# A change to a kernel

A Trainium2 kernel in raw Bass. Each change is traced through the code before it is run; then its result is given, and at the end why.

## The inputs

From the reference program:

~~~python
kernel_name = 'mk_prb_d1_jaxref_r8_6b6292'
~~~

The reference program's inputs, by name, type and shape:

~~~text
L0_attn_x: float32 [1, 1024, 256]
L0_attn_Wq: float32 [256, 2048]
L0_attn_Wk: float32 [256, 2048]
L0_attn_Wv: float32 [256, 2048]
L0_attn_Wproj: float32 [2048, 256]
L0_attn_q_rms_w: float32 [128]
L0_attn_k_rms_w: float32 [128]
L0_attn_subln_w: float32 [128]
L0_ffn_weight: float8_e4m3fn [256, 256]
L0_ffn_weight_scale: float32 []
L0_ffn_input_scale: bfloat16 []
~~~

## The kernel

This version passes the check below. Parts that the changes do not touch are left out, as marked.

~~~python
import numpy as np
import concourse.bass as bass
from concourse import mybir
from contextlib import ExitStack
def build_block(nc, x, wq, wk, wv, wproj, q_w, k_w, sub_w, ffn_w, ffn_ws, ffn_xs, out):
    f32, f32r, bf16 = mybir.dt.float32, mybir.dt.float32r, mybir.dt.bfloat16
    i32, u8 = mybir.dt.int32, mybir.dt.uint8
    ALU, ACT, AX = mybir.AluOpType, mybir.ActivationFunctionType, mybir.AxisListType
    P = 128
    T, C = x.shape[0], x.shape[1]
    D = q_w.shape[0]
    H = wq.shape[1] // D
    NT = T // P
    KT = C // P
    NPAIR = NT // 2
    EPS = 1e-5
# ... lines 17 to 34 stand in the diff
        if isinstance(h, int) and h == 0:
            return NPAIR + MISC_FIRST.index(job) + 1
        base = NPAIR + len(MISC_FIRST) + (h - 1) * len(MISC)
        if isinstance(h, int) and h == H - 1:
            return base + MISC_LAST.index(job) + 1
        if isinstance(h, int) and h == H:
            return base - len(MISC) + len(MISC_LAST) + MISC_TAIL.index(job) + 1
        return base + MISC.index(job) + 1
    def past(eng, sem, count):
        if not isinstance(count, int) or count > 0:
            eng.wait_ge(sem, count)
    ctx = ExitStack()
    with ctx:
        def sb(name, shape, dt=f32):
            return ctx.enter_context(nc.sbuf_tensor(name, shape, dt))
        def pb(name, shape, dt=f32):
            return ctx.enter_context(nc.psum_tensor(name, shape, dt))
        def sem(name):
# ... lines 53 to 59 stand in the diff
        acc = sb("acc", [P, NT, C])
        xT_hi = sb("xT_hi", [P, KT, T], f32r)
        xT_lo = sb("xT_lo", [P, KT, T], f32r)
        w_raw = sb("w_raw", [P, 2, KT, 3 * D])
        w_hi = sb("w_hi", [P, 2, KT, 3 * D], f32r)
        w_lo = sb("w_lo", [P, 2, KT, 3 * D], f32r)
# ... lines 66 to 68 left out
        stage = sb("stage", [P, 2, 2, 3 * D])
        squares = sb("squares", [P, 2, 2 * D])
        qk_ms = sb("qk_ms", [P, 2, 4])
        qk_r = sb("qk_r", [P, 2, 4])
        qk_n = sb("qk_n", [P, 2, 2, 2, D])
# ... lines 74 to 77 left out
        v_hi = sb("v_hi", [P, 2, NT, D], f32r)
        v_lo = sb("v_lo", [P, 2, NT, D], f32r)
# ... lines 80 to 82 left out
        row_sum = sb("row_sum", [P, 2, 2, 4])
        pT_hi = [sb(f"pT_hi{g}", [P, GROUPS[g][0] + 1, 4 * P], f32r) for g in range(2)]
        pT_lo = [sb(f"pT_lo{g}", [P, GROUPS[g][0] + 1, 4 * P], f32r) for g in range(2)]
# ... lines 86 to 93 stand in the diff
        mean_var = sb("mean_var", [P, NT, 2])
        rstd = sb("rstd", [P, NT])
        xs_b = sb("xs_b", [P, 1], bf16)
# ... lines 97 to 103 left out
        score_big = pb("score_big", [P, 1024])
# ... lines 105 to 107 left out
        qkv_ps = pb("qkv_ps", [P, 512])
        misc = pb("misc", [P, 512])
# ... lines 110 to 116 left out
        const_ready = sem("const_ready")
# ... lines 118 to 127 left out
        w8T_read = sem("w8T_read")
# ... lines 129 to 136 left out
        qkv_ready = sem("qkv_ready")
        qkv_read = sem("qkv_read")
# ... lines 139 to 153 left out
        scores_masked = sem("scores_masked")
        probs_ready = sem("probs_ready")
        pT_ready = sem("pT_ready")
        pT_hi_done = sem("pT_hi_done")
        pT_split = sem("pT_split")
        yT_ready = sem("yT_ready")
# ... lines 160 to 166 stand in the diff
        misc_read = sem("misc_read")
        stored = sem("stored")
        block = ctx.enter_context(nc.Block())
        wq_v = wq.rearrange("(k p) (h d) -> p k h d", p=P, d=D)
        wk_v = wk.rearrange("(k p) (h d) -> p k h d", p=P, d=D)
        wv_v = wv.rearrange("(k p) (h d) -> p k h d", p=P, d=D)
# ... lines 173 to 175 left out
        def over_heads(eng, body):
            body(0, 0, None, 0)
            body(1, 1, 0, 1)
            with eng.Fori(1, H // 2 - 1) as pair:
                body(pair * 2, 0, pair, None)
                body(pair * 2 + 1, 1, None, pair + 1)
            body(H - 2, 0, NT - 1, None)
            body(H - 1, 1, None, None)
        def scale_qk(eng, h, k):
            eng.tensor_tensor(
                qk_n[:, k % 2], stage_of(h, k)[:, :, 0:2 * D].rearrange("p t (a d) -> p t a d", d=D),
                qk_r[:, k % 2, :].rearrange("p (t a) -> p t a", a=2).unsqueeze(3).broadcast_to([P, 2, 2, D]),
                ALU.mult).then_inc(qk_normed, 1)
        w8T_ps = misc[:, :].bitcast(bf16)
        WARM_UP = 24
        KEEP_WARM = 10
        def qkv_bank(h, k):
            return yT_ps if isinstance(h, int) and k % 2 and (h == 0 or h == 1 and k <= 5) else qkv_ps
        def xT_bank(n):
            return (pT_ps[0][:, :], pT_ps[1][:, :], misc[:, :], score_small[:, :])[n]
        def first_ps(k):
            return (misc[:, :], score_small[:, :], score_big[:, 0:4 * P], score_big[:, 4 * P:8 * P])[k]
        def stage_of(h, k):
            if isinstance(h, int) and h == 0 and k >= 2:
                room = bias[:, 1, :] if k == 2 else probs[:, 1, :]
                return room[:, 0:6 * D].rearrange("p (t n) -> p t n", t=2)
            return stage[:, k % 2]
        def squares_of(h, k):
            if isinstance(h, int) and h == 0 and k % 2:
                return y_sq[:, 0, :].rearrange("p (t n) -> p t n", t=2)
            return squares[:, :, :]
# ... lines 207 to 218 stand in the diff
            return isinstance(h, int) and h == H - 1
        def score_at(i):
            w = (i + 1) * P
            if i < 4:
                return score_small, 0, [(0, w)]
            if w == 640:
                return score_big, 128, [(0, 384), (384, 640)]
            return score_big, 0, [(0, 512), (512, w)]
        @block.sync
        def _(sp):
# ... lines 229 to 231 left out
            def load_w(h, par):
                for n, w in enumerate((wq_v, wk_v, wv_v)):
                    sp.dma_start(w_raw[:, par, :, n * D:(n + 1) * D], w[:, :, h, :]).then_inc(w_loaded[par], 16)
# ... lines 235 to 239 left out
            def head(h, par, tile, after):
                if not (isinstance(h, int) and h + 2 >= H):
                    sp.wait_ge(w_split, h + 1)
                    load_w(h + 2, par)
                if not is_last(h):
                    past(sp, wp_split, h)
                    load_wp(h + 1, 1 - par)
            over_heads(sp, head)
            for g in range(2):
                for n, i in enumerate(GROUPS[g]):
                    if n % 2 == 0:
                        sp.wait_ge(misc_read, misc_done(H, f"proj{g}{'ab'[n // 2]}"))
# ... lines 252 to 254 left out
        def _(pool):
# ... lines 256 to 260 left out
            def then_x(ins, t, step):
                ins.then_inc(x_stepped, 1)
                pool.wait_ge(x_stepped, t * 3 + step)
                pool.nop(nofuse=True)
            pool.memset(minus_half[:, :], -0.5)
            link(pool.memset(ident[:, :], 0.0))
            pool.affine_select(out=ident[:, :], in_=ident[:, :], compare_op=ALU.not_equal, fill=1.0, base=0,
# ... lines 268 to 274 stand in the diff
                           allow_small_or_imprecise_dtypes=True))
            pool.affine_select(out=dist[:, :], in_=dist[:, :], compare_op=ALU.is_ge, fill=BIG, base=T - P,
                               pattern=[[-1, T]], channel_multiplier=1).then_inc(const_ready, 1)
# ... lines 278 to 281 left out
            def split_w(h, par):
                pool.wait_ge(w_loaded[par], 48 * (h // 2 + 1) if isinstance(h, int) else (h - par) * 24 + 48)
                past(pool, qkv_ready, (h - 1) * NT)
                pool.nop(nofuse=True)
                pool.tensor_copy(w_hi[:, par], w_raw[:, par]).then_inc(w_hi_done, 1)
                pool.wait_ge(w_hi_done, h + 1)
                pool.tensor_tensor(w_lo[:, par], w_raw[:, par], w_hi[:, par].bitcast(f32),
                                   ALU.subtract).then_inc(w_split, 1)
            def split_wp(h, par):
                pool.wait_ge(wp_loaded[par], 16 * (h // 2 + 1) if isinstance(h, int) else (h - par) * 8 + 16)
                past(pool, proj_ready, (h - 1) * 4)
                pool.nop(nofuse=True)
                pool.tensor_scalar(wp_raw[:, par], wp_raw[:, par], q_col[:, 3:4], None,
                                   ALU.mult).then_inc(wp_scaled, 1)
                pool.wait_ge(wp_scaled, h + 1)
                pool.nop(nofuse=True)
                pool.tensor_copy(wp_hi[:, par], wp_raw[:, par]).then_inc(wp_hi_done, 1)
                pool.wait_ge(wp_hi_done, h + 1)
                pool.tensor_tensor(wp_lo[:, par], wp_raw[:, par], wp_hi[:, par].bitcast(f32),
                                   ALU.subtract).then_inc(wp_split, 1)
            def norm_qk(h, k):
                n = NPAIR * h + k
                pool.wait_ge(qk_meansq, n + 1)
                pool.tensor_tensor(qk_r[:, k % 2, :], qk_ms[:, k % 2, :], minus_half[:, 0:4],
                                   ALU.pow).then_inc(qk_r_ready, 1)
                if isinstance(h, int) and h == 0:
                    return
                pool.wait_ge(qk_r_ready, n + 1)
                past(pool, qkT_ready, n - 1)
                scale_qk(pool, h, k)
            def split_v(h, par, k):
                n = NPAIR * h + k
                pool.wait_ge(qkv_read, 2 * n + 2)
                past(pool, yT_ready, 2 * (h - 1))
                pool.nop(nofuse=True)
                v = stage_of(h, k)[:, :, 2 * D:3 * D]
                pool.tensor_copy(v_hi[:, par, 2 * k:2 * k + 2, :], v).then_inc(v_hi_done, 1)
                pool.wait_ge(v_hi_done, n + 1)
                pool.nop(nofuse=True)
                pool.tensor_tensor(v_lo[:, par, 2 * k:2 * k + 2, :], v, v_hi[:, par, 2 * k:2 * k + 2, :].bitcast(f32),
                                   ALU.subtract).then_inc(v_split, 1)
            def clip_x(t):
                tokens = slice(t * P, (t + 1) * P) if isinstance(t, int) else bass.ds(t * P, P)
                flat = x_u[:, :].rearrange("p (k t) -> p k t", t=P)
                then_x(pool.tensor_tensor(flat, xT_hi[:, :, tokens].bitcast(f32), xT_lo[:, :, tokens].bitcast(f32), ALU.add), t, 1)
                then_x(pool.tensor_scalar(x_u[:, :], x_u[:, :], ffn_s[:, 1:2], 1.0, ALU.mult, ALU.mult), t, 2)
                pool.tensor_scalar(x_u[:, :], x_u[:, :], E4M3_MAX, -E4M3_MAX, ALU.min, ALU.max).then_inc(x_clipped, 1)
            def round_x(t):
                pool.wait_ge(x_step_ready, t + 1)
                past(pool, ffn_ready, t)
                pool.nop(nofuse=True)
# ... lines 333 to 341 stand in the diff
            norm_qk(0, 0)
            norm_qk(0, 1)
            split_v(0, 0, 0)
            norm_qk(0, 2)
            norm_qk(0, 3)
            for k in (1, 2, 3):
                split_v(0, 0, k)
            pool.wait_ge(small_loaded, 80)
# ... lines 350 to 378 stand in the diff
                pe.matmul(dst, a_hi, b_hi, start=start, stop=False)
                pe.matmul(dst, a_hi, b_lo, start=False, stop=False)
                return pe.matmul(dst, a_lo, b_hi, start=False, stop=stop)
            def bank_free(h, job):
                if isinstance(h, int) and h < 0:
                    return
                tail = isinstance(h, int) and h == H
                jobs = MISC_TAIL if tail else MISC_LAST if is_last(h) else MISC
                if isinstance(h, int) and h == 0:
                    jobs = MISC_FIRST
                bank = bank_of(h, job)
# ... lines 390 to 404 stand in the diff
                    before = "qkT3" if isinstance(h, int) and h <= 1 else "proj1b"
                    pe.wait_ge(misc_read, misc_done(h - 1, before))
            def project(h, par, k):
                if k == 0:
                    pe.wait_ge(w_split, h + 1)
# ... lines 410 to 417 stand in the diff
                                   start=kt == 0, stop=kt == KT - 1)
                last.then_inc(qkv_ready, 1)
            def transpose_qk(h, par, k, now):
                bank_free(now, f"qkT{k}")
                pe.wait_ge(qk_normed, NPAIR * h + k + 1)
                ps = first_ps(k) if isinstance(now, int) and now < 0 else job_ps(0, f"qkT{k}")
                for a in range(2):
                    for t in range(2):
                        last = pe.transpose(ps[:, (2 * a + t) * P:(2 * a + t + 1) * P],
                                            qk_n[:, k % 2, t, a, :], ident[:, :])
                last.then_inc(qkT_ready, 1)
            def score(h, par, s):
                i, n = ORDER[s], NT * h + s
                if s == 0:
                    pe.wait_ge(misc_read, misc_done(h - 1, "qkT3"))
                past(pe, scores_masked, n - 1)
# ... lines 434 to 438 left out
            def transpose_probs(h, s):
                pe.wait_ge(probs_ready, NT * h + s + 1)
                for k, (a, b) in enumerate(CHUNKS[s]):
                    c = CPH * h + CHUNK0[s] + k
                    ps = pT_ps[(CHUNK0[s] + k) % 2]
                    past(pe, pT_split, c - 1)
                    for j in range(a, b):
                        last = pe.transpose(ps[:, (j - a) * P:(j - a + 1) * P],
                                            probs[:, s % 2, j * P:(j + 1) * P], ident[:, :])
                    last.then_inc(pT_ready, 1)
            def attend(h, par, g, half):
                nj = GROUPS[g][0] + 1
                weight = [sum(i >= j for i in GROUPS[g]) for j in range(nj)]
                cut = next(j for j in range(nj + 1) if 2 * sum(weight[:j]) >= sum(weight))
                if half == 0:
# ... lines 454 to 476 stand in the diff
                    pe.wait_ge(w8T_read, 1)
                if half == 0:
                    pe.wait_ge(y_split, 2 * h + g + 1)
                    pe.wait_ge(wp_split, h + 1)
                for r in (2 * half, 2 * half + 1):
                    at = (slice(None), g, slice(r * P, (r + 1) * P))
                    last = product(job_ps(h + 1, f"proj{g}{'ab'[half]}")[:, (r % 2) * C:(r % 2 + 1) * C], yT_hi[at], yT_lo[at],
                                   wp_hi[:, par], wp_lo[:, par])
                last.then_inc(proj_ready, 1)
            pe.wait_ge(const_ready, 2)
            def warm(count):
                for _ in range(count):
                    pe.matmul(score_big[:, 0:4 * P], ident_b[:, :], ident_b[:, :].unsqueeze(1).broadcast_to([P, 4, P]),
                              start=True, stop=True)
            warm(WARM_UP)
            def transpose_x(n):
                half, kt = n // KT, n % KT
                pe.wait_ge(xn_ready, 4 * half + 4)
                for t in range(4):
                    last = pe.transpose(xT_bank(n)[:, t * P:(t + 1) * P],
                                        bias_xn(4 * half + t)[:, kt * P:(kt + 1) * P], ident[:, :])
# ... lines 498 to 517 left out
            def transpose_w8():
                pe.wait_ge(wb_ready, 1)
                pe.wait_ge(misc_read, misc_done(0, "qkT3"))
# ... lines 521 to 531 left out
            def head(h, par, tile, after):
                first, last = isinstance(h, int) and h == 0, is_last(h)
                for s in range(NT):
                    if s == 2 and not last and not first:
# ... lines 536 to 538 left out
                    elif not last:
                        score(h + 1, 1 - par, 0)
                    if s == 0:
                        if not last and not first:
# ... lines 543 to 550 stand in the diff
                            attend(h - 1, 1 - par, 1, 1)
                    if s == 3 and tile is not None:
                        ffn(h, tile)
# ... lines 554 to 569 stand in the diff
                            transpose_qk(h + 1, 1 - par, 2, h)
                    if s == 6:
                        if not last:
                            transpose_qk(h + 1, 1 - par, 3, h)
                        attend(h, par, 0, 1)
                        if not first:
# ... lines 576 to 578 left out
                    transpose_probs(h, s)
                    if s == 7 and first:
                        transpose_w8()
# ... lines 582 to 593 stand in the diff
        def _(act):
            def copy_qkv(h, k):
                n, pair = NT * h + k, NPAIR * h + k // 2
# ... lines 597 to 601 left out
                act.activation(stage_of(h, k // 2)[:, k % 2, :], qkv_bank(h, k)[:, 0:3 * D], ACT.Copy).then_inc(qkv_read, 1)
            def square_qk(h, k):
                n = NPAIR * h + k
                act.wait_ge(qkv_read, 2 * n + 2)
                past(act, qk_meansq, n - (1 if isinstance(h, int) and h == 0 else 0))
                act.activation(squares_of(h, k), stage_of(h, k)[:, :, 0:2 * D], ACT.Square).then_inc(qk_squared, 1)
            def qk_hi(h, par, k):
                ps = first_ps(k) if isinstance(h, int) and h == 0 else job_ps(0, f"qkT{k}")
                act.wait_ge(qkT_ready, NPAIR * h + k + 1)
                at = slice(2 * k * P, (2 * k + 2) * P)
                act.activation(qT_hi[:, par, at], ps[:, 0:2 * P], ACT.Copy, scale=q_col[:, 2:3])
                act.activation(kT_hi[:, par, at], ps[:, 2 * P:4 * P], ACT.Copy).then_inc(qkT_hi_done, 1)
            def exps(h, par, s):
                i, n = ORDER[s], NT * h + s
                g, r = RANK[i]
                act.wait_ge(scores_masked, n + 1)
                act.activation(probs[:, s % 2, 0:(i + 1) * P], probs[:, s % 2, 0:(i + 1) * P], ACT.Exp,
                               bias=neg_max[:, par, s:s + 1], scale=-1.0,
                               accum_out=row_sum[:, par, g, r:r + 1]).then_inc(probs_ready, 1)
            def probs_hi(h, s):
                g, r = RANK[ORDER[s]]
                for k, (a, b) in enumerate(CHUNKS[s]):
                    act.wait_ge(pT_ready, CPH * h + CHUNK0[s] + k + 1)
# ... lines 625 to 633 stand in the diff
                if isinstance(h, int) and h == 1:
                    act.wait_ge(v_split, NPAIR)
                act.activation(bias[:, par, :], dist[:, :], ACT.Copy, scale=slopes[:, bass.ds(h, 1)]
# ... lines 637 to 640 left out
            act.dma_start(xs_b[:, :], ffn_xs.broadcast_to([P, 1])).then_inc(small_loaded, 16)
            act.dma_start(ffn_s[:, 2:3], ffn_ws.broadcast_to([P, 1])).then_inc(small_loaded, 16)
# ... lines 643 to 659 left out
            act.wait_ge(const_ready, 3)
            act.wait_ge(wq_col_ready, 1)
            for k in range(NPAIR):
                qk_hi(0, 0, k)
# ... lines 664 to 669 left out
            def head(h, par, tile, after):
                first, last = isinstance(h, int) and h == 0, is_last(h)
                for s in range(NT):
                    if s % 2:
                        exps(h, par, s)
                    if s > 0:
# ... lines 676 to 683 stand in the diff
                        qk_hi(h + 1, 1 - par, 2)
                    if s == 0 and not last and not first:
# ... lines 686 to 702 stand in the diff
                        act.wait_ge(w8T_ready, 1)
                        act.activation(w8T[:, :, :].rearrange("p k o -> p (k o)"), w8T_ps[:, 0:KT * C],
                                       ACT.Copy).then_inc(w8T_read, 1)
# ... lines 706 to 715 stand in the diff
            def link(ins):
                steps[0] += 1
                ins.then_inc(dve_step, 1)
                dve.wait_ge(dve_step, steps[0])
            def mean_squares(h, k):
                n = NPAIR * h + k
                dve.wait_ge(qk_squared, n + 1)
                past(dve, qk_normed, n - 1)
                dve.tensor_reduce(qk_ms[:, k % 2, :], squares_of(h, k).rearrange("p t (a d) -> p (t a) d", d=D),
                                  AX.X, ALU.add).then_inc(qk_summed, 1)
                dve.wait_ge(qk_summed, n + 1)
                dve.tensor_scalar(qk_ms[:, k % 2, :], qk_ms[:, k % 2, :], 1.0 / D, EPS,
                                  ALU.mult, ALU.add).then_inc(qk_meansq, 1)
            def qk_lo(h, par, k):
                ps = first_ps(k) if isinstance(h, int) and h == 0 else job_ps(0, f"qkT{k}")
                dve.wait_ge(qkT_hi_done, NPAIR * h + k + 1)
                at = slice(2 * k * P, (2 * k + 2) * P)
                dve.scalar_tensor_tensor(qT_lo[:, par, at], ps[:, 0:2 * P], q_col[:, 2:3],
                                         qT_hi[:, par, at].bitcast(f32), ALU.mult, ALU.subtract)
                dve.tensor_tensor(kT_lo[:, par, at], ps[:, 2 * P:4 * P], kT_hi[:, par, at].bitcast(f32),
                                  ALU.subtract).then_inc(misc_read, 1)
            def mask(h, par, s):
                i, n = ORDER[s], NT * h + s
# ... lines 739 to 743 left out
                if s == 1 and isinstance(h, int) and h == 0:
                    dve.wait_ge(v_split, NPAIR)
                s2, h2 = (s - 2, h) if s >= 2 else (s - 2 + NT, h - 1)
                past(dve, pT_ready, CPH * h2 + CHUNK0[s2 + 1])
                dve.nop(nofuse=True)
                dve.tensor_tensor_reduce(out=probs[:, s % 2, 0:w], in0=ps[:, at:at + w],
                                         in1=bias[:, par, (NT - 1 - i) * P:(NT - 1 - i) * P + w],
                                         scale=1.0, scalar=3.0e38, op0=ALU.add, op1=ALU.min,
                                         accum_out=neg_max[:, par, s:s + 1]).then_inc(scores_masked, 1)
            def probs_lo(h, s):
                g, r = RANK[ORDER[s]]
                for k, (a, b) in enumerate(CHUNKS[s]):
                    dve.wait_ge(pT_hi_done, CPH * h + CHUNK0[s] + k + 1)
                    dve.tensor_tensor(pT_lo[g][:, a:b, r * P:(r + 1) * P],
                                      pT_ps[(CHUNK0[s] + k) % 2][:, 0:(b - a) * P].rearrange("p (j t) -> p j t", t=P),
                                      pT_hi[g][:, a:b, r * P:(r + 1) * P].bitcast(f32),
                                      ALU.subtract).then_inc(pT_split, 1)
            def y_lo(h, g):
# ... lines 762 to 774 stand in the diff
                for r in (2 * half, 2 * half + 1):
                    t = GROUPS[g][r]
                    last = dve.scalar_tensor_tensor(acc[:, t, :], job_ps(h + 1, f"proj{g}{'ab'[half]}")[:, (r % 2) * C:(r % 2 + 1) * C],
                                                    y_r[:, g, r:r + 1], acc[:, t, :], ALU.mult, ALU.add)
                last.then_inc(misc_read, 1)
# ... lines 780 to 787 left out
            def variances(half):
# ... lines 789 to 792 left out
                dve.tensor_scalar(rstd[:, at], mean_var[:, at, 1], EPS, None, ALU.add).then_inc(var_ready, 1)
            def normed(half):
                dve.wait_ge(rstd_ready, half + 1)
                for t in tiles_of(half):
                    dve.tensor_scalar(bias_xn(t), acc[:, t, :], mean_var[:, t, 0:1], rstd[:, t:t + 1],
                                      ALU.subtract, ALU.mult).then_inc(xn_ready, 1)
            def split_xT(n):
                half, kt = n // KT, n % KT
                at = slice(half * 512, (half + 1) * 512)
# ... lines 802 to 807 stand in the diff
            moments(1)
            variances(1)
            split_xT(0)
            dve.wait_ge(w_hi_done, 1)
            dve.tensor_tensor(w_lo[:, 0], w_raw[:, 0], w_hi[:, 0].bitcast(f32), ALU.subtract).then_inc(w_split, 1)
# ... lines 813 to 815 left out
            dve.scalar_tensor_tensor(q_col[:, 2:3], q_col[:, 0:1], -SCALE, q_col[:, 1:2],
                                     ALU.mult, ALU.mult).then_inc(wq_col_ready, 1)
            split_xT(2)
            split_xT(3)
            def step_of_x(t):
# ... lines 821 to 824 left out
                dve.tensor_scalar(x_m[:, :], x_m[:, :], 2.0 ** -6, 1.5 * 2.0 ** 20, ALU.max,
                                  ALU.mult).then_inc(x_step_ready, 1)
            code, sign, mag = y_sq[:, 0, :].bitcast(i32), y_sq[:, 0, :], y_sq[:, 1, :]
            wide = wb[:, :, :].rearrange("p k i -> p (k i)")
            def decode_w8(s):
                if s == 0:
                    dve.wait_ge(w8_loaded, 16)
                    dve.wait_ge(qk_meansq, NPAIR)
# ... lines 833 to 835 left out
                if s == 2:
                    link(dve.tensor_scalar(sign, code, 128, -2.0, ALU.is_ge, ALU.mult))
                if s == 3:
                    link(dve.tensor_scalar(mag.bitcast(i32), mag.bitcast(i32), 112 << 23, None, ALU.bitwise_or))
                if s == 4:
                    link(dve.tensor_scalar(mag, mag, 256.0, None, ALU.mult))
                if s == 5:
                    link(dve.tensor_scalar(wide, mag, 2.0, -(2.0 ** -6), ALU.mult, ALU.add))
                if s == 6:
                    link(dve.tensor_tensor(mag, mag, wide, ALU.min))
                    dve.scalar_tensor_tensor(wide, sign, 1.0, mag, ALU.add, ALU.mult).then_inc(wb_ready, 1)
            def norm_first(k):
                dve.wait_ge(qk_r_ready, k + 1)
                past(dve, qkT_ready, k - 1)
# ... lines 850 to 856 left out
            qk_lo(0, 0, 0)
            norm_first(2)
            norm_first(3)
            qk_lo(0, 0, 1)
            qk_lo(0, 0, 2)
            qk_lo(0, 0, 3)
            mask(0, 0, 0)
            def add_ffn(t):
                dve.wait_ge(ffn_ready, t + 1)
                rows = acc[:, t, :] if isinstance(t, int) else acc[:, bass.ds(t, 1), :].rearrange("p t c -> p (t c)")
                dve.scalar_tensor_tensor(rows, yT_ps[:, 0:C], ffn_s[:, 3:4], rows, ALU.mult, ALU.add
                                         ).then_inc(ffn_added, 1)
            def head(h, par, tile, after):
                first, last = isinstance(h, int) and h == 0, is_last(h)
                for s in range(NT):
                    if s == 3 and tile is not None:
                        add_ffn(tile)
                    if s in (3, 5) and not last:
# ... lines 875 to 882 stand in the diff
                        y_lo(h, 0)
                        probs_lo(h, NT - 1)
                    if s < NT - 1:
                        mask(h, par, s + 1)
                    elif not last:
                        mask(h + 1, 1 - par, 0)
                    if first:
                        decode_w8(s)
                    if first and s == 4:
                        link(dve.tensor_copy(ffn_s[:, 0:1], xs_b[:, :]))
                        link(dve.reciprocal(ffn_s[:, 1:2], ffn_s[:, 0:1]))
                        dve.tensor_tensor(ffn_s[:, 3:4], ffn_s[:, 0:1], ffn_s[:, 2:3], ALU.mult).then_inc(ffn_scaled, 1)
# ... lines 895 to 908 stand in the diff
                    if s == 3 and not last:
                        mean_squares(h + 1, 2)
                    if s == 2 and not first:
                        y_lo(h - 1, 1)
                    if s == 6 and not first:
# ... lines 914 to 924 stand in the diff
           L0_attn_subln_w, L0_ffn_weight, L0_ffn_weight_scale, L0_ffn_input_scale):
    import concourse.bacc as bacc
    from concourse.bass_utils import run_bass_kernel_spmd
# ... lines 928 to 948 left out
~~~

## The check

Each version is built for the chip and then run in the instruction-level simulator with its race detector on. The run must end, and the outputs must be finite and agree with the reference within bounds. A version can fail by a data race, a semaphore race, a deadlock, NaN or inf, wrong values, a read of memory that it has not written, or a refusal by the build. The simulator fills memory that was never written with NaN and refuses most reads of bytes that still belong to an earlier tile. The race detector takes semaphore waits and drains, with what follows from them, as order. Queue order serves between TensorE's matmuls and transposes, except in the row-tile case below; on another engine it does not order a compute instruction's write after an earlier compute instruction's read, whatever the distance. It also counts as data races, when nothing orders them, two engines on one PSUM bank and 32-partition quadrant, reads included; two matmuls from different row tiles of one tiling mode into one bank and quadrant; and two Pool instructions in which different Q7 cores both read or both write the same 16 partitions, the cores being counted from each operand's start partition. A wait on an engine's compute instruction covers its earlier compute instructions. Most reads of SBUF or PSUM bytes last written under another tensor's name are refused, padding included.

## Change 1, to the kernel above

~~~diff
--- before.py
+++ after.py
@@ -17,18 +17,18 @@
     SCALE = float(D) ** -0.5
     BIG = 1e30
     E4M3_MAX = 448.0
-    ORDER = [7, 3, 6, 2, 5, 1, 4, 0]
+    ORDER = [7, 0, 6, 1, 5, 2, 4, 3]
     GROUPS = [sorted(ORDER[:4], reverse=True), sorted(ORDER[4:], reverse=True)]
     RANK = {i: (g, GROUPS[g].index(i)) for g in range(2) for i in GROUPS[g]}
     CHUNKS = [[(j, min(j + 4, i + 1)) for j in range(0, i + 1, 4)] for i in ORDER]
     CHUNK0 = [sum(len(c) for c in CHUNKS[:s]) for s in range(NT + 1)]
     CPH = CHUNK0[NT]
-    MISC = ["ss0", "proj0a", "proj0b", "qkT0", "ss1", "qkT1", "qkT2", "qkT3", "proj1a", "proj1b"]
-    JOB_BANK = {"ss0": "qkv", "proj0b": "yT", "ss1": "yT", "qkT2": "qkv", "proj1a": "qkv"}
-    TAIL_BANK = {"ss0": "qkv", "proj0a": "small", "proj0b": None, "ss1": "big0", "proj1a": "qkv", "proj1b": "big1"}
+    MISC = ["proj0a", "proj0b", "qkT0", "qkT1", "qkT2", "qkT3", "proj1a", "proj1b"]
+    JOB_BANK = {"proj0b": "yT", "qkT0": "yT", "qkT2": "qkv", "proj1a": "qkv"}
+    TAIL_BANK = {"proj0a": "small", "proj0b": None, "proj1a": "qkv", "proj1b": "big1"}
     MISC_FIRST = [m for m in MISC if m.startswith("qkT")]
     MISC_LAST = [m for m in MISC if not m.startswith("qkT")]
-    MISC_TAIL = ["ss0", "proj0a", "ss1", "proj0b", "proj1a", "proj1b"]
+    MISC_TAIL = ["proj0a", "proj0b", "proj1a", "proj1b"]
     def misc_done(h, job):
         if isinstance(h, int) and h < 0:
             return int(job[3]) + 1
@@ -53,7 +53,6 @@
             return ctx.enter_context(nc.semaphore(name))
         ident = sb("ident", [P, P])
         ident_b = sb("ident_b", [P, P], bf16)
-        ones = sb("ones", [P, 1])
         minus_half = sb("minus_half", [P, NT])
         slopes = sb("slopes", [P, H])
         dist = sb("dist", [P, T])
@@ -86,8 +85,14 @@
         yT_hi = sb("yT_hi", [P, 2, 4 * P], f32r)
         yT_lo = sb("yT_lo", [P, 2, 4 * P], f32r)
         y_sq = sb("y_sq", [P, 2, 4 * P])
+        y_blocks = sb("y_blocks", [P, 4 * P])
+        y_part = sb("y_part", [P, 16])
+        y_pair = sb("y_pair", [P, 4, 2, 4], f32r)
+        y_pick = sb("y_pick", [P, 4, 9])
+        quarters = sb("quarters", [P, P], f32r)
+        quarter_row = sb("quarter_row", [P, 32])
+        in_quarter = sb("in_quarter", [P, 2, 4])
         y_ms = sb("y_ms", [P, 2, 4])
-        y_el2 = sb("y_el2", [P, 2, 4])
         y_r = sb("y_r", [P, 2, 4])
         q_col = sb("q_col", [P, 4])
         stats = sb("stats", [P, NT, 6])
@@ -160,7 +165,14 @@
         y_hi_done = sem("y_hi_done")
         y_squared = sem("y_squared")
         y_split = sem("y_split")
-        ss_ready = sem("ss_ready")
+        y_turned = sem("y_turned")
+        y_summed = sem("y_summed")
+        y_part_hi = sem("y_part_hi")
+        y_paired = sem("y_paired")
+        y_crossed = sem("y_crossed")
+        y_picked = sem("y_picked")
+        quarter_made = sem("quarter_made")
+        y_meaned = sem("y_meaned")
         el2_ready = sem("el2_ready")
         y_normed = sem("y_normed")
         proj_ready = sem("proj_ready")
@@ -207,12 +219,12 @@
         def bank_of(h, job):
             if isinstance(h, int) and h == H:
                 return TAIL_BANK[job]
-            if is_last(h) and job == "ss1":
-                return None
             return JOB_BANK.get(job)
         def job_ps(h, job):
             return {"yT": yT_ps[:, :], "qkv": qkv_ps[:, :], "small": score_small[:, :], "big0": score_big[:, 0:4 * P],
                     "big1": score_big[:, 4 * P:8 * P]}.get(bank_of(h, job), misc[:, :])
+        def sum_ps(h, g):
+            return score_big[:, 0:32] if is_last(h) and g == 1 else qkv_ps[:, 3 * D:3 * D + 32]
         def bias_xn(t):
             return bias[:, t // 4, (t % 4) * C:(t % 4 + 1) * C]
         def is_last(h):
@@ -268,7 +280,6 @@
                                pattern=[[-1, P]], channel_multiplier=1).then_inc(const_ready, 1)
             pool.wait_ge(const_ready, 1)
             pool.tensor_copy(ident_b[:, :], ident[:, :]).then_inc(const_ready, 1)
-            pool.memset(ones[:, :], 1.0)
             for h in range(H):
                 pool.memset(slopes[:, h:h + 1], float(np.float32(2.0 ** (-0.5 * (h + 1)))))
             link(pool.iota(dist[:, :], pattern=[[-1, T]], base=T - P, channel_multiplier=1,
@@ -333,9 +344,19 @@
                 then_x(pool.tensor_tensor(x_u[:, :], x_u[:, :], x_m[:, :], ALU.add), t, 3)
                 pool.tensor_tensor(xqT[:, :, :].rearrange("p k t -> p (k t)"), x_u[:, :], x_m[:, :],
                                    ALU.subtract).then_inc(xq_ready, 1)
-            def norm_y(h, g, now):
-                pool.wait_ge(misc_read, misc_done(now, f"ss{g}"))
+            def norm_y(h, g):
+                pool.wait_ge(y_meaned, 2 * h + g + 1)
                 pool.tensor_tensor(y_r[:, g, :], y_ms[:, g, :], minus_half[:, 0:4], ALU.pow).then_inc(y_normed, 1)
+            def split_y(h, g):
+                pool.wait_ge(y_summed, 2 * h + g + 1)
+                past(pool, y_crossed, 2 * h + g)
+                pool.nop(nofuse=True)
+                part = y_part[:, :].rearrange("p (r c) -> p r c", c=4)
+                pool.tensor_copy(y_pair[:, :, 0, :], part).then_inc(y_part_hi, 1)
+                pool.wait_ge(y_part_hi, 2 * h + g + 1)
+                pool.nop(nofuse=True)
+                pool.tensor_tensor(y_pair[:, :, 1, :], part, y_pair[:, :, 0, :].bitcast(f32),
+                                   ALU.subtract).then_inc(y_paired, 1)
             pool.wait_ge(w_split, 1)
             pool.wait_ge(xn_ready, NT)
             split_w(1, 1)
@@ -350,29 +371,36 @@
             pool.wait_ge(xT_read, 2 * KT)
             def head(h, par, tile, after):
                 first, last = isinstance(h, int) and h == 0, is_last(h)
-                if not first:
-                    norm_y(h - 1, 0, h)
                 if tile is not None:
                     round_x(tile)
+                if not first:
+                    split_y(h - 1, 0)
                 if not (isinstance(h, int) and h + 2 >= H):
                     split_w(h + 2, par)
+                if not first:
+                    norm_y(h - 1, 0)
                 if not last:
                     for k in range(NPAIR - 1):
                         split_v(h + 1, 1 - par, k)
                         norm_qk(h + 1, k)
+                        if k == 1 and not first:
+                            split_y(h - 1, 1)
                     split_v(h + 1, 1 - par, NPAIR - 1)
+                    norm_qk(h + 1, NPAIR - 1)
+                else:
+                    split_y(h - 1, 1)
                 if not first:
-                    norm_y(h - 1, 1, h)
-                if not last:
-                    norm_qk(h + 1, NPAIR - 1)
+                    norm_y(h - 1, 1)
                 split_wp(h, par)
                 if after is not None:
                     if first:
                         pool.wait_ge(ffn_scaled, 1)
                     clip_x(after)
             over_heads(pool, head)
-            norm_y(H - 1, 0, H)
-            norm_y(H - 1, 1, H)
+            split_y(H - 1, 0)
+            norm_y(H - 1, 0)
+            split_y(H - 1, 1)
+            norm_y(H - 1, 1)
         @block.tensor
         def _(pe):
             def product(dst, a_hi, a_lo, b_hi, b_lo, start=True, stop=True):
@@ -390,15 +418,15 @@
                 if tail and bank in ("small", "big0", "big1"):
                     pe.wait_ge(scores_masked, NT * H)
                     return
-                if job == "ss0":
-                    pe.wait_ge(qkv_read, min(NT * (h + 1) + 1, NT * H) if isinstance(h, int) else NT * h + NT + 1)
-                    pe.wait_ge(misc_read, misc_done(h - 1, "qkT2" if isinstance(h, int) and h == 1 else "proj1a"))
-                    return
-                same = [m for m in jobs[:jobs.index(job)] if bank_of(h, m) == bank and (m != "ss0" or tail)]
+                same = [m for m in jobs[:jobs.index(job)] if bank_of(h, m) == bank]
+                if bank == "qkv":
+                    past(pe, y_picked, 2 * h - 1 if tail else 2 * h)
                 if same:
                     pe.wait_ge(misc_read, misc_done(h, same[-1]))
                 elif bank == "qkv":
                     pe.wait_ge(qkv_read, NT * (min(h + 2, H) if isinstance(h, int) else h + 2))
+                elif bank == "yT" and isinstance(h, int) and h == 0:
+                    pe.wait_ge(qkv_read, NT + 6)
                 elif bank == "yT":
                     pe.wait_ge(y_split, 2 * h)
                 else:
@@ -410,8 +438,6 @@
                 past(pe, qkv_read, NT * h + k - (1 if isinstance(h, int) and (h == 0 or h == 1 and 1 <= k <= 6) else 0))
                 if k == 0 and not (isinstance(h, int) and h <= 1):
                     pe.wait_ge(misc_read, misc_done(h - 2, "proj1a" if not (isinstance(h, int) and h == 2) else "qkT2"))
-                if k == 1 and not (isinstance(h, int) and h <= 1):
-                    pe.wait_ge(misc_read, misc_done(h - 1, "ss0"))
                 for kt in range(KT):
                     at = (slice(None), kt, slice(k * P, (k + 1) * P))
                     last = product(qkv_bank(h, k)[:, 0:3 * D], xT_hi[at], xT_lo[at], w_hi[:, par, kt], w_lo[:, par, kt],
@@ -454,23 +480,25 @@
                     pe.wait_ge(pT_split, CPH * h + CHUNK0[4 * (g + 1)])
                     pe.wait_ge(v_split, NPAIR * (h + 1))
                     past(pe, y_split, 2 * h + g)
-                    if g == 0 and not (isinstance(h, int) and h == 0):
-                        pe.wait_ge(misc_read, misc_done(h, "ss1"))
-                    elif g == 0:
-                        pe.wait_ge(qkv_read, NT + 6)
+                    if g == 0:
+                        pe.wait_ge(misc_read, misc_done(h, "proj0b" if is_last(h) else "qkT0"))
                 for j in range(0, cut) if half == 0 else range(cut, nj):
                     w = weight[j] * P
                     last = product(yT_ps[:, 0:w], v_hi[:, par, j, :], v_lo[:, par, j, :],
                                    pT_hi[g][:, j, 0:w], pT_lo[g][:, j, 0:w], start=j == 0, stop=j == nj - 1)
                 if half == 1:
                     last.then_inc(yT_ready, 1)
-            def sum_squares(h, g, now):
-                bank_free(now, f"ss{g}")
-                pe.wait_ge(y_squared, 2 * h + g + 1)
-                for r in range(4):
-                    last = pe.matmul(job_ps(h + 1, f"ss{g}")[:, r:r + 1], y_sq[:, g, r * P:(r + 1) * P], ones[:, 0:1],
-                                     start=True, stop=True)
-                last.then_inc(ss_ready, 1)
+            def sum_y(h, g):
+                pe.wait_ge(y_paired, 2 * h + g + 1)
+                past(pe, y_picked, 2 * h + g)
+                if g == 0 and is_last(h):
+                    pe.wait_ge(misc_read, misc_done(h, "proj1a"))
+                elif g == 0 and is_last(h + 1):
+                    pe.wait_ge(misc_read, misc_done(h, "proj1a"))
+                elif is_last(h):
+                    pe.wait_ge(scores_masked, NT * H)
+                pe.matmul(sum_ps(h, g), quarters[:, :], y_pair[:, :, :, :].rearrange("p r l c -> p (r l c)"),
+                          start=True, stop=True).then_inc(y_crossed, 1)
             def project_out(h, par, g, half, now):
                 bank_free(now, f"proj{g}{'ab'[half]}")
                 if isinstance(now, int) and now == 1 and (g, half) == (0, 0):
@@ -543,8 +571,9 @@
                             project(h + 1, 1 - par, 0)
                         if not first:
                             attend(h - 1, 1 - par, 1, 0)
-                            sum_squares(h - 1, 0, h)
                     if s == 1:
+                        if not first:
+                            sum_y(h - 1, 0)
                         if not last and not first:
                             project(h + 1, 1 - par, 1)
                         if not first:
@@ -554,16 +583,17 @@
                     if s in (2, 3, 4):
                         if not last and s > 2:
                             project(h + 1, 1 - par, 2 * s - 2)
-                        if s == 4 and not first:
-                            sum_squares(h - 1, 1, h)
-                        elif not first:
+                        if s == 4 and not last:
+                            transpose_qk(h + 1, 1 - par, 0, h)
+                            transpose_qk(h + 1, 1 - par, 1, h)
+                        if s < 4 and not first:
                             if s == 3 and tile is not None:
                                 pe.wait_ge(ffn_added, tile + 1)
                             project_out(h - 1, 1 - par, 0, s - 2, h)
                         if not last:
                             project(h + 1, 1 - par, 2 * s - 1)
-                    if s in (3, 4) and not last:
-                        transpose_qk(h + 1, 1 - par, s - 3, h)
+                    if s == 4 and not first:
+                        sum_y(h - 1, 1)
                     if s == 5:
                         attend(h, par, 0, 0)
                         if not last:
@@ -582,12 +612,12 @@
                     if s == 7 and not first and not last:
                         project_out(h - 1, 1 - par, 1, 1, h)
             over_heads(pe, head)
-            sum_squares(H - 1, 0, H)
             project_out(H - 1, 1, 0, 0, H)
+            sum_y(H - 1, 0)
             attend(H - 1, 1, 1, 0)
             attend(H - 1, 1, 1, 1)
             project_out(H - 1, 1, 0, 1, H)
-            sum_squares(H - 1, 1, H)
+            sum_y(H - 1, 1)
             project_out(H - 1, 1, 1, 0, H)
             project_out(H - 1, 1, 1, 1, H)
         @block.scalar
@@ -625,9 +655,11 @@
                     act.activation(pT_hi[g][:, a:b, r * P:(r + 1) * P],
                                    pT_ps[(CHUNK0[s] + k) % 2][:, 0:(b - a) * P].rearrange("p (j t) -> p j t", t=P),
                                    ACT.Copy).then_inc(pT_hi_done, 1)
-            def y_out(h, g):
+            def square_y(h, g):
                 act.wait_ge(yT_ready, 2 * h + g + 1)
+                past(act, y_turned, 2 * h + g - 1)
                 act.activation(y_sq[:, g, :], yT_ps[:, :], ACT.Square).then_inc(y_squared, 1)
+            def y_hi(h, g):
                 act.activation(yT_hi[:, g, :], yT_ps[:, :], ACT.Copy).then_inc(y_hi_done, 1)
             def make_bias(h, par):
                 past(act, scores_masked, NT * (h - 1))
@@ -676,8 +708,8 @@
                         probs_hi(h, s - 1)
                     elif not first:
                         probs_hi(h - 1, NT - 1)
-                    if s == 4 and not last:
-                        qk_hi(h + 1, 1 - par, 0)
+                    if s == 2 and not first:
+                        square_y(h - 1, 1)
                     if s in (1, 2, 3, 4) and not last and not (first and s == 1):
                         copy_qkv(h + 1, [0, 1, 2, 4, 6][s])
                     if s == 6 and not last:
@@ -686,17 +718,19 @@
                         copy_qkv(h + 1, 0)
                     if s % 2 == 0:
                         exps(h, par, s)
-                    if s == 5 and not last:
-                        qk_hi(h + 1, 1 - par, 1)
+                    if s == 4 and not last:
+                        qk_hi(h + 1, 1 - par, 0)
                     if s == 1 and not last and not first:
                         square_qk(h + 1, 0)
                     if s == 5 and not last:
                         make_bias(h + 1, 1 - par)
                     if s == 2 and not first:
-                        y_out(h - 1, 1)
+                        y_hi(h - 1, 1)
                     if s in (2, 3, 4) and not last:
                         copy_qkv(h + 1, 2 * s - 1)
                         square_qk(h + 1, s - 1)
+                    if s == 4 and not last:
+                        qk_hi(h + 1, 1 - par, 1)
                     if s == 6 and not last:
                         qk_hi(h + 1, 1 - par, 3)
                     if isinstance(h, int) and (h, s) == (1, 1):
@@ -706,10 +740,12 @@
                     if s == 7:
                         if first:
                             act.wait_ge(wb_ready, 1)
-                        y_out(h, 0)
+                        square_y(h, 0)
+                        y_hi(h, 0)
             over_heads(act, head)
             probs_hi(H - 1, NT - 1)
-            y_out(H - 1, 1)
+            square_y(H - 1, 1)
+            y_hi(H - 1, 1)
         @block.vector
         def _(dve):
             steps = [0]
@@ -762,13 +798,28 @@
                 dve.wait_ge(y_hi_done, 2 * h + g + 1)
                 dve.tensor_tensor(yT_lo[:, g, :], yT_ps[:, :], yT_hi[:, g, :].bitcast(f32),
                                   ALU.subtract).then_inc(y_split, 1)
+            def part_y(h, g):
+                n = 2 * h + g
+                dve.wait_ge(y_squared, n + 1)
+                dve.transpose(y_blocks[:, :], y_sq[:, g, :]).then_inc(y_turned, 1)
+                dve.wait_ge(y_turned, n + 1)
+                past(dve, y_paired, n)
+                dve.nop(nofuse=True)
+                dve.tensor_reduce(y_part[:, :], y_blocks[:, :].rearrange("p (b j) -> p b j", j=32),
+                                  AX.X, ALU.add).then_inc(y_summed, 1)
             def y_mean(h, par, g):
-                dve.scalar_tensor_tensor(y_el2[:, g, :], row_sum[:, par, g, :], EPS, row_sum[:, par, g, :],
+                n = 2 * h + g
+                dve.scalar_tensor_tensor(y_pick[:, :, 8], row_sum[:, par, g, :], EPS, row_sum[:, par, g, :],
                                          ALU.mult, ALU.mult).then_inc(el2_ready, 1)
-                dve.wait_ge(el2_ready, 2 * h + g + 1)
-                dve.wait_ge(ss_ready, 2 * h + g + 1)
-                dve.scalar_tensor_tensor(y_ms[:, g, :], job_ps(h + 1, f"ss{g}")[:, 0:4], 1.0 / D, y_el2[:, g, :],
-                                         ALU.mult, ALU.add).then_inc(misc_read, 1)
+                dve.wait_ge(y_crossed, n + 1)
+                dve.tensor_tensor(y_pick[:, :, 0:8], sum_ps(h, g).rearrange("p (r n) -> p r n", n=8),
+                                  in_quarter[:, :, :].rearrange("p l c -> p (l c)").unsqueeze(1).broadcast_to([P, 4, 8]),
+                                  ALU.mult).then_inc(y_picked, 1)
+                dve.wait_ge(el2_ready, n + 1)
+                dve.wait_ge(y_picked, n + 1)
+                past(dve, y_normed, n - 1)
+                dve.nop(nofuse=True)
+                dve.tensor_reduce(y_ms[:, g, :], y_pick[:, :, :], AX.X, ALU.add).then_inc(y_meaned, 1)
             def add_out(h, g, half):
                 dve.wait_ge(proj_ready, 4 * h + 2 * g + half + 1)
                 dve.wait_ge(y_normed, 2 * h + g + 1)
@@ -802,6 +853,17 @@
                 dve.wait_ge(xT_hi_done, n + 1)
                 dve.tensor_tensor(xT_lo[:, kt, at], xT_bank(n), xT_hi[:, kt, at].bitcast(f32),
                                   ALU.subtract).then_inc(xT_read, 1)
+            def quarter_tables():
+                dve.wait_ge(const_ready, 1)
+                dve.tensor_reduce(quarter_row[:, :], ident[:, :].rearrange("p (a i) -> p i a", i=32),
+                                  AX.X, ALU.add).then_inc(quarter_made, 1)
+                dve.tensor_reduce(in_quarter[:, 0, :], ident[:, :].rearrange("p (c i) -> p c i", i=32),
+                                  AX.X, ALU.add).then_inc(quarter_made, 1)
+                dve.wait_ge(quarter_made, 2)
+                dve.tensor_scalar(quarters[:, :].rearrange("p (c i) -> p c i", i=32),
+                                  quarter_row[:, :].unsqueeze(1).broadcast_to([P, 4, 32]), 1.0 / D, None, ALU.mult)
+                dve.tensor_copy(in_quarter[:, 1, :], in_quarter[:, 0, :]).then_inc(quarter_made, 1)
+            quarter_tables()
             moments(0)
             variances(0)
             normed(0)
@@ -875,8 +937,8 @@
                         mean_squares(h + 1, 1 if s == 3 else 3)
                     if s > 0:
                         probs_lo(h, s - 1)
-                    if s in (4, 5) and not last:
-                        qk_lo(h + 1, 1 - par, s - 4)
+                    if s == 5 and not last:
+                        qk_lo(h + 1, 1 - par, 1)
                     if s == 6 and not last:
                         qk_lo(h + 1, 1 - par, 2)
                     if s == NT - 1:
@@ -895,14 +957,21 @@
                     if s == 0 and not first:
                         if not (isinstance(h, int) and h == 1):
                             add_out(h - 2, 1, 1)
+                    if s == 1 and not first:
                         y_mean(h - 1, 1 - par, 0)
                     if s == 0 and tile is not None:
                         step_of_x(tile)
+                    if s == 0 and not first:
+                        part_y(h - 1, 0)
+                    if s == 2 and not first:
+                        part_y(h - 1, 1)
+                    if s == 4 and not last:
+                        qk_lo(h + 1, 1 - par, 0)
                     if s == 6 and not last:
                         qk_lo(h + 1, 1 - par, 3)
                     if s == 1 and not last:
                         mean_squares(h + 1, 0)
-                    if s == 4 and not first:
+                    if s == 5 and not first:
                         y_mean(h - 1, 1 - par, 1)
                     if s in (2, 3) and not first:
                         add_out(h - 1, 0, s - 2)
@@ -914,11 +983,13 @@
                         add_out(h - 1, 1, 0)
             over_heads(dve, head)
             add_out(H - 2, 1, 1)
+            part_y(H - 1, 0)
             y_mean(H - 1, 1, 0)
             add_out(H - 1, 0, 0)
             y_lo(H - 1, 1)
+            part_y(H - 1, 1)
+            add_out(H - 1, 0, 1)
             y_mean(H - 1, 1, 1)
-            add_out(H - 1, 0, 1)
             add_out(H - 1, 1, 0)
             add_out(H - 1, 1, 1)
 def kernel(L0_attn_x, L0_attn_Wq, L0_attn_Wk, L0_attn_Wv, L0_attn_Wproj, L0_attn_q_rms_w, L0_attn_k_rms_w,
~~~

### Trace

Step 1, hunks in order.
- ORDER becomes [7,0,6,1,5,2,4,3]. GROUPS, RANK, CHUNKS and the MISC lists change. ss0 and ss1 go, and qkT0 moves to the yT bank.
- `ones` and `y_el2` go. y_blocks, y_part, y_pair, y_pick, quarters, quarter_row and in_quarter arrive.
- ss_ready goes. y_turned, y_summed, y_part_hi, y_paired, y_crossed, y_picked, quarter_made and y_meaned arrive.
- bank_of loses its special case. sum_ps returns qkv_ps columns 3D:3D+32, or score_big 0:32 for the last head with g 1.
- Pool: the ones memset goes, norm_y waits on y_meaned, split_y is new, and the head order changes.
- PE bank_free: the ss0 branch goes, a y_picked wait for bank qkv and an NT+6 wait for yT in head 0 arrive.
- PE project: the k == 1 wait on ss0 goes.
- PE attend, sum_y, head order and tail change.
- ACT: y_out is split into square_y and y_hi, and qk_hi(0) and qk_hi(1) move.
- DVE: part_y, a new y_mean, quarter_tables, head order and tail change.

Step 2, sizes. NT = 8 and NPAIR = 4. yT_ps holds 4P = 512 columns, and `q_w` gives D. y_sq[:, g, :] is [128, 512], y_blocks is the same shape, and the reduction over j = 32 gives 16 values, the size of y_part. `y_pair` holds 4*2*4 = 32 columns, as sum_ps does. The heads fill 128 partitions, so D = 128 is implied by `quarters` and by the transposes, and 3D + 32 = 416 fits the 512 columns of qkv_ps. Growth is roughly 2048+64+128+144+512+128+32 bytes per partition. The full total cannot be formed because lines are left out.

Step 3, new names written before read. quarter_tables waits const_ready 1 for ident, then writes quarter_row and in_quarter[:,0], waits quarter_made 2, and writes quarters and in_quarter[:,1]. The PE reads quarters in sum_y, after y_paired, hence after DVE's y_summed, which DVE issued and completed behind quarter_tables. y_pick[:, :, 8] comes from the el2 instruction and 0:8 from the multiply. The reduction waits both el2_ready and y_picked. These are all written before use.

Step 4, misc_read order against MISC in a middle head. DVE increments at s=2 proj0a, s=3 proj0b, s=4 qkT0 (late block), s=5 qkT1, s=6 qkT2 then qkT3, then add_out(h-1,1,0), and proj1b in the next head at s=0. This is the order of MISC, so misc_done counts agree.

Step 5, does anything wait for ever? For head h, part_y(h-1,0) runs at DVE s=0, Pool split_y(h-1,0) follows round_x, whose x_step_ready is issued on DVE before part_y. PE sum_y(h-1,0) stands at s=1 and y_mean at DVE s=1, so norm_y(h-1,0) can run before add_out(h-1,0,0) at s=2. For g=1, part_y is at s=2. split_y sits behind norm_qk(h+1,1), which needs mean_squares(h+1,1) at DVE s=3 and qkT_ready 4(h+1), all from the previous head. sum_y is at s=4, y_mean at s=5, and transpose_qk 2 at PE s=5 waits y_picked 2h. No cycle is seen.

Step 6, head 0 with qkT0 in yT. The wait is `pe.wait_ge(qkv_read, NT + 6)`, met by copy_qkv(1,5) at ACT s=3, while the transpose is at PE s=4. qkv_bank puts head 1's odd k up to 5 in yT_ps, so all of those are read. This one closes.

Step 7, sum_y(h-1,0) against ACT's copy of the same bank. project(h+1,0) wrote qkv_ps at PE s=0 and copy_qkv(h+1,0) reads it at ACT s=0. Does sum_y wait for that copy? The copy stands before `exps(h, par, 0)`, and PE's transpose_probs(h,0) at the end of s=0 waits probs_ready 8h+1. A wait on exps covers ACT's earlier copy, so sum_y at s=1 is ordered after it.

Step 8, what follows sum_y on PE. Take h=1, the first head with `not first`. At s=1 PE issues `sum_y(0, 0)`, a matmul into qkv_ps 3D:3D+32 incrementing y_crossed to 1, and right behind it `project(2, 0, 1)`. The bank is qkv_bank(2,1): h is neither 0 nor 1, so it is qkv_ps, columns 0:3D. Its waits are now only `past(pe, qkv_read, NT * h + k ...)`, that is qkv_read >= 17, met by copy_qkv(2,0). The `k == 0` wait does not apply. The deleted lines were `if k == 1 ...: pe.wait_ge(misc_read, misc_done(h - 1, "ss0"))`, the one wait holding this write behind the DVE read.

On DVE, y_mean(0,·,0) at s=1 waits y_crossed 1 and reads `sum_ps(h, g)` = qkv_ps 3D:3D+32 over 128 partitions, incrementing y_picked to 1. Does PE wait on y_picked before project(2,1)? sum_y waits `past(pe, y_picked, 0)`, which is nothing, and bank_free is not called by project. qkv_read 17 was reached before sum_y, by step 7, so it cannot carry the later DVE read. Nothing orders the PE write and the DVE read of one bank and quadrant. The columns are disjoint, but the Trainium skill's PSUM page says a collision goes by bank and quadrant, disjoint columns included. This is a data race. Middle heads repeat it: h=4 has sum_y(3,0), then project(5,1) with qkv_read 41 only.

Step 9, sum_y(h-1,1) at s=4. PE issues `project(h + 1, 1 - par, 7)` into qkv_ps and then sum_y(h-1,1) into the same bank. ACT's copy_qkv(h+1,7) at s=4 reads qkv_ps once project 7 is done. sum_y waits y_paired 2h, whose Pool chain reaches back to split_v(h+1,1), that is qkv_read up to copy 3 only, and y_picked 2h-1. For g=1 and not last there is no further wait. ACT read and PE write share the bank unordered, a second race.

Step 10, later users of qkv. qkT2 and proj1a go through bank_free, `past(pe, y_picked, ... 2 * h)`, so both picks of head h-1 are in. The tail uses 2H-1 for proj1a, covering the g=0 pick, while g=1 lies in score_big behind scores_masked. That side is guarded.

Step 11, operands. The DVE transpose is on 32x32 blocks in SBUF, the multiply has one PSUM input, and Pool touches only SBUF in split_y. Nothing is refused on the printed lines.

Step 12, weighing. The race of step 8 is met first, in head 1 at s=1, on every schedule a detector by ordering considers. Step 9 follows at s=4. The values may well come out right, since the columns differ. The forecast is a PSUM bank data race on qkv_ps.

Verdict before the run: it fails with a data race (chance of passing: 5 in 100).

### Result

The version failed with a data race.

~~~text
PsumBankConflict: PSUM bank conflict (core 0): DVE READ(qkv_ps) and the earlier PE WRITE(qkv_ps) both use PSUM bank 6, partitions 0-31, and nothing orders them: the earlier instruction is PE instruction #323 and engine DVE is only synchronized with PE instructions through #317.
Prior Instruction I-1198 :  PE Matmult out=[dt.float32@qkv_ps_set:[[512, 128], [1, 384]]] in=[dt.float32r@w_hi_set+384:[[1536, 128], [1, 384]], dt.float32r@xT_lo_set+1152:[[2048, 128], [1, 128]]] start_tensor_calc=False stop_tensor_calc=True tile_size=(128, 128) tile_position=(0, 0)  update:S[qkv_ready]++1
Current Instruction I-3734 : DVE TensorTensor wait:S[y_crossed]>=1 out=[dt.float32@y_pick_set:[[36, 128], [9, 4], [1, 8]]] in=[dt.float32@qkv_ps_set+384:[[512, 128], [1, 32]], dt.float32@in_quarter_set:[[8, 128], [0, 4], [1, 8]]] op=AluOpType.mult  update:S[y_picked]++1
~~~

## Trying a fix

Step 8 found it: PE's I-1198 is project(2, 0, 1), last kt (`xT_lo_set+1152`), and DVE's I-3734 is the pick of y_mean(0, 1, 0), reading `qkv_ps_set+384`. Step 9's copy of block 7 needs a wait too. A repair supplies y_picked before block 1 and qkv_read before the g = 1 sum.

~~~diff
--- before.py
+++ after.py
@@ -439,4 +439,6 @@
                 if k == 0 and not (isinstance(h, int) and h <= 1):
                     pe.wait_ge(misc_read, misc_done(h - 2, "proj1a" if not (isinstance(h, int) and h == 2) else "qkT2"))
+                if k == 1 and not (isinstance(h, int) and h <= 1):
+                    pe.wait_ge(y_picked, 2 * h - 3)
                 for kt in range(KT):
                     at = (slice(None), kt, slice(k * P, (k + 1) * P))
@@ -498,4 +500,6 @@
                 elif is_last(h):
                     pe.wait_ge(scores_masked, NT * H)
+                elif g == 1 and not is_last(h + 1):
+                    pe.wait_ge(qkv_read, NT * (h + 3))
                 pe.matmul(sum_ps(h, g), quarters[:, :], y_pair[:, :, :, :].rearrange("p r l c -> p (r l c)"),
                           start=True, stop=True).then_inc(y_crossed, 1)
~~~

Block 1 of head h follows the g = 0 pick of head h - 2, which makes the count 2h - 3; DVE reaches it with score 2 already issued. The g = 1 sum follows all NT * (h + 3) copies, and ACT's last one needs only earlier PE work. Both waits look free of a cycle. What remains is a fault hidden behind the first, most likely in left-out lines or in the new order of heads. Chance of passing: 80 in 100.

The patched version passed the check.

The run confirms that the two waits together satisfy the check without a deadlock; neither was tried alone, and the patched version was not run on a chip. The patch cures the fault. It gives up PE running block 1 while DVE picks. Against "y_mean(0, 1, 0)": head 1 has par 1, so the call is y_mean(0, 0, 0). Against "needs only earlier PE work": ACT's `exps(h, par, s)` at s == 4 first waits for DVE's scores_masked.

## Why change 1 failed

The deciding rule is that of the check, the message and the Trainium skill's PSUM page: two engines on one bank and quadrant need an order, disjoint columns included. That page measured it as a hardware error with wrong reads, so an overlap on a chip would do harm. Before the change, the deleted wait on "ss0" held block 1 behind DVE's read, and the g = 1 sum lay in yT_ps, apart from ACT's copy of block 7.

The trace in hindsight. The forecast was right, by the right cause. Step 8 decided it, and the reported pair is the one it named. The second race, of step 9, follows from the printed waits but was not shown by a run of its own; the patched version has a wait for it as well. The message confirms 3D = 384. The patched version keeps the same operand forms for transpose, pick and split, which supports step 11 for the build and simulator only. Step 5's search for a cycle was partial, and the body of `copy_qkv` is partly left out, so its own waits remain unseen; the passing run shows no deadlock with the two waits added.

To carry over. When a small result moves into spare columns of a PSUM bank that another job keeps writing, and a wait on the old result is deleted, check that every other engine's access to the same bank and quadrant is ordered against both the write and the read of the new result, by a wait of its own or by what follows from others, because disjoint columns give no protection.
